# A change to a kernel

A Trainium2 kernel in raw Bass. Each change is traced through the code before it is run; then its result is given, and at the end why.

## The inputs

From the reference program:

~~~python
kernel_name = 'mk_flamingo_gated_d2_seqx_r8_2a051a'
~~~

The reference program's inputs, by name, type and shape:

~~~text
x: float32 [64, 128, 128]
ctx_1024: float32 [64, 77, 128]
mask_BxS2_bf1: bool [64, 77]
g_xattn: float32 [2]
g_ffn: float32 [2]
L0_xattn_Wq: float32 [128, 1024]
L0_xattn_Wk: float32 [128, 1024]
L0_xattn_Wv: float32 [128, 1024]
L0_xattn_Wo: float32 [1024, 128]
L0_xattn_bo: float32 [128]
L0_ffn_W_in: float32 [128, 512]
L0_ffn_b_in: float32 [512]
L0_ffn_W_out: float32 [512, 128]
L0_ffn_b_out: float32 [128]
L1_xattn_Wq: float32 [1024, 128]
L1_xattn_Wkv: float32 [2048, 128]
L1_xattn_Wout: float32 [128, 1024]
L1_xattn_b_out: float32 [128]
L1_ffn_W_fc: float32 [512, 128]
L1_ffn_W_proj: float32 [128, 512]
~~~

## The kernel

This version passes the check below. Parts that the changes do not touch are left out, as marked.

~~~python
from contextlib import ExitStack
import concourse.bass as bass
import concourse.mybir as mybir
F32 = mybir.dt.float32
F32R = mybir.dt.float32r
BF16 = mybir.dt.bfloat16
U8 = mybir.dt.uint8
ALU = mybir.AluOpType
ACT = mybir.ActivationFunctionType
X_AXIS = mybir.AxisListType.X
BATCH, QUERIES, KEYS, CH = 64, 128, 77, 128
HEADS, HEAD_DIM, FF = 16, 64, 512
INNER = HEADS * HEAD_DIM
GROUP = 4
GROUPS = BATCH // GROUP
PAIR = 2 * GROUP
HK = HEADS * KEYS
# ... lines 18 to 21 left out
UNITS = [(0, 6), (6, 12), (12, 16)]
BANKS3 = [(0, 4), (4, 8), (8, CHUNKS)]
TILE_KEYS = 16
TILES = -(-KEYS // TILE_KEYS)
TAIL = KEYS - TILE_KEYS * (TILES - 1)
OCTET = PAIR * KEYS
QUARTERS = 4
# ... lines 29 to 32 left out
CTX = 4
# ... lines 34 to 39 left out
RANGE, SCALE = 4, 3
def wait(engine, sem, value):
    if not isinstance(value, int) or value > 0:
        engine.wait_ge(sem, value)
# ... lines 44 to 57 left out
def load_x(sp, p, w, g):
    wait(sp, p["x_in"][g % 4], 16 * (g // 4))
    rows = slice(g * GROUP, (g + 1) * GROUP)
    sp.dma_start(p["X"][:, rows, :], w["x"][rows].rearrange("b q d -> q b d")).then_inc(p["x_in"][g % 4], 16)
def context_buffers(nc, s, layer):
    c = {"C": s.enter_context(nc.sbuf_tensor(f"C_{layer}", [KEYPAD, CTX, GROUP, CH], F32)),
         "Chi": s.enter_context(nc.sbuf_tensor(f"Chi_{layer}", [128, CTX, KEYCOLS], F32R)),
         "Clo": s.enter_context(nc.sbuf_tensor(f"Clo_{layer}", [128, CTX, KEYCOLS], F32R)),
         "Vhi": s.enter_context(nc.sbuf_tensor(f"Vhi_{layer}", [128, 2, OCTET], F32R)),
         "Vlo": s.enter_context(nc.sbuf_tensor(f"Vlo_{layer}", [128, 2, OCTET], F32R))}
    c["c_in"] = [s.enter_context(nc.semaphore(f"c_in{i}_{layer}")) for i in range(CTX)]
    for n in ("ct_turned", "chi_out", "clo_out", "tiled"):
        c[n] = s.enter_context(nc.semaphore(f"{n}_{layer}"))
    return c
def load_context(sp, c, dram, g):
    sp.dma_start(c["C"][0:KEYS, g % CTX, :, :], dram[g * GROUP:(g + 1) * GROUP].rearrange("b k d -> k b d")
                 ).then_inc(c["c_in"][g % CTX], 16)
def turn_context(nc, p, c, bank, g):
    for b in range(GROUP):
        last = nc.tensor.transpose(bank[:, b * KEYPAD:(b + 1) * KEYPAD], c["C"][0:KEYPAD, g % CTX, b, :],
                                   p["ident"][0:KEYPAD, 0:KEYPAD])
    last.then_inc(c["ct_turned"], 1)
def by_key(x, width):
    return x[:, 0:GROUP * width].rearrange("p (b k) -> p b k", k=width)[:, :, 0:KEYS]
def context_hi(nc, c, bank, g):
    nc.scalar.activation(by_key(c["Chi"][:, g % CTX, :], KEYS), by_key(bank, KEYPAD), ACT.Copy).then_inc(c["chi_out"], 1)
# ... lines 84 to 101 stand in the diff
    turn = "v" if "v" in w["turn"] else "o"
    with ExitStack() as tmp:
        raw = raw_weights(p, w)
        heads_first = tmp.enter_context(nc.sbuf_tensor(f"w_hd_{turn}{layer}", [128, INNER_CHUNKS, 128], F32))
# ... lines 106 to 110 left out
        ctx_banks = [tmp.enter_context(nc.psum_tensor(f"ctx_bank{layer}_{i}", [128, 512], F32)) for i in range(2)]
        if layer == 1:
            m_in, bias_made = tmp.enter_context(nc.semaphore("m_in")), tmp.enter_context(nc.semaphore("bias_made"))
            M8 = tmp.enter_context(nc.sbuf_tensor("M8", [BATCH, KEYS], U8))
            MB = tmp.enter_context(nc.sbuf_tensor("MB", [BATCH, HEADS, KEYS], F32))
        sem = {n: tmp.enter_context(nc.semaphore(f"{n}_{layer}")) for n in
               ("padded", "params_in", "turned", "turned_out", "folded", "hi_done", "lo_done", "gate_done")}
# ... lines 118 to 121 left out
        def _(sp):
            if layer == 0:
                load_weights(sp, p, w, loaded, "vo")
            else:
                sp.dma_start(M8[:, :], w["mask"].rearrange("o (b k) -> (o b) k", k=KEYS)).then_inc(m_in, 16)
            for g in range(CTX):
                sp.wait_ge(sem["padded"], g + 1)
                load_context(sp, ctx, ctx_dram, g)
# ... lines 130 to 139 left out
        def _(pool):
            if layer == 0:
# ... lines 142 to 144 left out
                nc.gpsimd.memset(p["ones"][:, :], 1.0)
                nc.gpsimd.memset(p["onesb"][:, :], 1.0)
                pool.wait_ge(p["const"], 2)
                for m in (p["ident"], p["identb"]):
# ... lines 149 to 155 stand in the diff
            pe.wait_ge(loaded[turn], 16)
            for half in range(2):
                for j in range(4):
                    c = 4 * half + j
# ... lines 160 to 178 stand in the diff
            act.dma_start(borow[:, :], w["bias"].partition_broadcast(128)).then_inc(sem["params_in"], 16)
            for half in range(2):
# ... lines 181 to 194 stand in the diff
        def _(dve):
            for i in range(CTX):
                nc.vector.memset(ctx["C"][:, i, :, :], 0.0).then_inc(sem["padded"], 1)
            if layer == 1:
# ... lines 199 to 208 stand in the diff
                    nc.vector.tensor_tensor(p["Blo"][:, heads, :], banks[2 * half + odd][:, :, :],
                                            p["Bhi"][:, heads, :].bitcast(F32), ALU.subtract).then_inc(sem["lo_done"], 1)
            dve.wait_ge(sem["gate_done"], 1)
            dve.wait_ge(sem["params_in"], 32)
            nc.vector.tensor_scalar(p["gbias"][:, :], borow[:, :], p["gate"][:, 0:1], None, ALU.mult)
def tile_rows(t):
    return 128 if t < TILES - 1 else PAIR * TAIL
def attention(nc, p, layer, ctx, ctx_dram, w, loaded, ffn=None):
    with ExitStack() as s:
        def sb(name, shape, dt=F32):
            return s.enter_context(nc.sbuf_tensor(f"{name}_{layer}", shape, dt))
        def ps(name, shape):
            return s.enter_context(nc.psum_tensor(f"{name}_{layer}", shape, F32))
        def sem(name):
            handle = s.enter_context(nc.semaphore(f"{name}_{layer}"))
            if layer == 0:
                p["spent"].append(handle.num)
            return handle
        Chi, Clo, Vhi, Vlo = ctx["Chi"], ctx["Clo"], ctx["Vhi"], ctx["Vlo"]
        G = sb("G", [128, 2, GROUP, HEADS, KEYS])
# ... lines 229 to 232 left out
        E = [sb(f"E{i}", [128, HEADS, KEYS]) for i in range(2)]
        PN = [sb(f"PN{i}", [128, HK]) for i in range(2)]
        XN = sb("XN", [128, GROUP, CH])
        XT = sb("XT", [128, 2, GROUP, QUERIES])
        BN = sb("BN", [128, GROUP, 6])
# ... lines 238 to 240 left out
        MX = sb("MX", [128, HEADS])
        SM = sb("SM", [128, HEADS])
        RC = sb("RC", [128, 2, HEADS])
# ... lines 244 to 250 left out
        hd = {n: (E[i][:, :, :].rearrange("p h k -> p (h k)")[:, 0:INNER] if layer == 0 else raw[n]
                  ).rearrange("p (j c) -> p j c", c=CH) for i, n in enumerate("qk")}
        live = CH if layer == 0 else CH - 1
        c_in, ct_turned, chi_out, clo_out, tiled = (ctx[n] for n in ("c_in", "ct_turned", "chi_out", "clo_out", "tiled"))
        if layer == 1:
# ... lines 256 to 261 stand in the diff
        v_in = [sem(f"v_in{i}") for i in range(VRING)]
        p_turned, p_out = sem("p_turned"), sem("p_out")
        out_ready, x_done, xb_done = sem("out_ready"), sem("x_done"), sem("xb_done")
        bn_done, mv_done, ve_done, rs_done, xn_done = sem("bn_done"), sem("mv_done"), sem("ve_done"), sem("rs_done"), sem("xn_done")
        xt_turned, xt_out = sem("xt_turned"), sem("xt_out")
        bn2_done, mv2_done, ve2_done = sem("bn2_done"), sem("mv2_done"), sem("ve2_done")
# ... lines 268 to 277 left out
        FIRST = BLOCKS + HEADS
        SCALED, ROUNDED = 4, 5
        OCTETS = BATCH // PAIR
        def products(t):
            keys = [("key", (t % GROUP) * 4 + j) for j in range(4)] if t // GROUP + 1 < GROUPS else []
            octet, n = t // PAIR + 1, t % PAIR
            start = octet * BLOCKS + sum(PLAN[:n])
            values = [("value", start + j) for j in range(PLAN[n])] if octet < OCTETS else []
            out = []
            for j in range(4):
                out += keys[j:j + 1] + values[j:j + 1]
            return out
# ... lines 290 to 295 stand in the diff
        def _(sp):
            def send(v):
                octet, t, q = v // BLOCKS, v % BLOCKS // QUARTERS, v % QUARTERS
# ... lines 299 to 301 left out
            def fetch(t):
                octet, b = t // PAIR, t % PAIR
# ... lines 304 to 306 left out
                wait(sp, out_ready, t - VRING + 1)
                for n in range(TILES):
                    keys = TILE_KEYS if n < TILES - 1 else TAIL
                    sp.dma_start(V[t % VRING][0:8 * keys, n, :], p["values"][octet % 2, n, :, b * keys:(b + 1) * keys, :]
                                 ).then_inc(v_in[t % VRING], 16)
            def place_bias(g):
                sp.dma_start(G[CH - 1:CH, g % 2, :, :, :].rearrange("o b h k -> o (b h k)"),
                             p["bias"][g * GROUP:(g + 1) * GROUP, :].rearrange("b n -> (b n)").unsqueeze(0)
# ... lines 315 to 326 left out
            for t in range(BATCH):
# ... lines 328 to 333 left out
                if t % GROUP == 0 and group + CTX < GROUPS:
                    sp.wait_ge(ct_turned, group + 1)
# ... lines 336 to 339 left out
                if t % PAIR == 0 and t // PAIR >= 1:
                    for back in range(VRING):
                        last = t - 1 - back
                        sp.wait_ge(v_in[last % VRING], 16 * TILES * (last // VRING + 1))
# ... lines 344 to 351 left out
        def _(pe):
# ... lines 353 to 373 left out
            def turn_weight(n, half):
                step = 2 * "qk".index(n) + half
                pe.wait_ge(loaded[n], 16)
                wait(pe, w_turned_out, step - 1)
# ... lines 378 to 381 left out
            def fold(half):
# ... lines 383 to 387 left out
                for j in range(4):
                    for odd in range(2):
                        rows = slice(64 * odd, 64 * odd + 64)
                        last = nc.tensor.matmul(fold_banks[half][odd][:, j, :], hd["k"][rows, 4 * half + j, :],
                                                hd["q"][rows, 4 * half + j, :], start=True, stop=True)
                last.then_inc(folded, 1)
            def later_context(g):
# ... lines 395 to 403 stand in the diff
                if n == 13:
                    fold(0)
                if n == 15:
# ... lines 407 to 412 left out
            for n in range(BLOCKS, FIRST):
                wait(pe, first_out[n % 2], n // 2 - 1)
# ... lines 415 to 419 left out
            def slot(t):
                half, b, group = (t // GROUP) % 2, t % GROUP, t // GROUP
                cur, prev = t < BATCH, t >= 1
                nxt = cur and group + 1 < GROUPS
                todo = products(t) if cur else []
                def produce(j):
                    if j < len(todo):
                        kind, which = todo[j]
                        m = MADE[t] + j
                        wait(pe, made_out, m - 1)
                        if kind == "key":
                            if b == 0:
                                pe.wait_ge(chi_out, group + 2)
                                pe.wait_ge(clo_out, group + 2)
                            make_keys(pP[m % 2], group + 1, which).then_inc(made, 1)
                        else:
                            if t % PAIR == 0:
                                pe.wait_ge(tiled, 8 * (which // BLOCKS + 1))
                            make_values(pP[m % 2], which).then_inc(made, 1)
                def scores(u):
                    if not cur:
                        return
                    if u == 0 and b == 0:
                        pe.wait_ge(xt_out, group + 1)
                        wait(pe, made_out, MADE[t])
                    wait(pe, shifted, (t - 1) * 3 + u + 1)
                    h0, h1 = UNITS[u]
                    out = pS[u][:, 0:(h1 - h0) * KEYS]
                    if layer == 1 and u == 0 and b == 0:
                        pe.wait_ge(bias_in[half], 16 * (group // 2 + 1))
                    nc.tensor.matmul(out, XT[:, half, b, :], G[:, half, b, h0:h1, :].rearrange("p h k -> p (h k)"),
                                     start=True, stop=True).then_inc(score_ready, 1)
                def chunk(c):
                    n, hh = c // 2, c % 2
                    rows = 128 if n < TILES - 1 else 8 * TAIL
                    return n, hh, 256 * n + rows * hh, rows
                def turn_probs(n):
                    if not prev:
                        return
                    c0, c1 = BANKS3[n]
                    if n < 2:
# ... lines 461 to 467 stand in the diff
                                                   p["ident"][:, :])
                    last.then_inc(p_turned, 1)
                def weigh(n):
# ... lines 471 to 473 left out
                    if n == 0:
                        wait(pe, x_done, t - 1)
                        pe.wait_ge(v_in[(t - 1) % VRING], 16 * TILES * ((t - 1) // VRING + 1))
# ... lines 477 to 489 left out
                if b == 2 and nxt:
                    wait(pe, x_done, t - 1)
                    turn_x(group + 1)
                if b == 3 and cur and group + CTX < GROUPS:
                    wait(pe, x_done, t - 1)
                    pe.wait_ge(c_in[group % CTX], 16 * (group // CTX + 2))
                    turn_context(nc, p, ctx, pO, group + CTX)
                if layer == 0 and t == 5:
                    pe.wait_ge(x_done, t - 1)
# ... lines 499 to 502 left out
                if layer == 0 and t == 17:
                    pe.wait_ge(x_done, t - 1)
# ... lines 505 to 515 left out
                if prev:
                    if b == 2 and nxt:
                        pe.wait_ge(xt_out, group + 2)
                    if b == 3 and cur and group + CTX < GROUPS:
                        pe.wait_ge(chi_out, group + CTX + 1)
# ... lines 521 to 538 left out
        def _(act):
# ... lines 540 to 546 left out
            def values_out(bank, v):
                rows = tile_rows(v % BLOCKS // QUARTERS)
                wait(act, sent[v % RING], 16 * (v // RING))
# ... lines 550 to 553 left out
            def fold_hi(half):
                act.wait_ge(folded, half + 1)
                for odd in range(2):
                    nc.scalar.activation(p["Ahi"][:, places(0, half, odd), :], fold_banks[half][odd], ACT.Copy,
                                         scale=HEAD_DIM ** -0.5).then_inc(ahi_out, 1)
# ... lines 559 to 567 left out
            for g in range(2, CTX):
                act.wait_ge(ct_turned, g + 1)
# ... lines 570 to 574 left out
            def slot(t):
                b, group = t % GROUP, t // GROUP
                cur, prev = t < BATCH, t >= 1
                nxt = cur and group + 1 < GROUPS
                todo = products(t) if cur else []
                def produced(j):
                    if j < len(todo):
                        kind, which = todo[j]
                        m = MADE[t] + j
                        if b == 0 and j == 0:
                            wait(act, score_ready, t * 3)
# ... lines 586 to 590 left out
                def exps(u):
                    if cur:
                        h0, h1 = UNITS[u]
                        act.wait_ge(shifted, t * 3 + u + 1)
                        e = E[t % 2][:, h0:h1, :]
                        nc.scalar.activation(e, e, ACT.Exp).then_inc(exp_done, 1)
                def probs_out(n):
                    if prev:
                        c0, c1 = BANKS3[n]
                        rows = 128 if n < 2 else 8 * TAIL
                        act.wait_ge(p_turned, (t - 1) * 3 + n + 1)
                        if n == 0:
                            wait(act, out_ready, t - 1)
# ... lines 604 to 611 left out
                if b == 3 and cur and group + CTX < GROUPS:
                    act.wait_ge(ct_turned, group + CTX + 1)
                    act.wait_ge(tiled, 4 * (group + 1))
# ... lines 615 to 640 left out
        def _(dve):
            def statistics(g):
                if layer == 0:
                    dve.wait_ge(p["x_in"][g % 4], 16 * (g // 4 + 1))
                for b in range(GROUP):
                    last = nc.vector.bn_stats(BN[:, b, :], p["X"][:, g * GROUP + b, :])
                last.then_inc(bn_done, 1)
                dve.wait_ge(bn_done, g + 1)
                for b in range(GROUP):
                    last = nc.vector.bn_aggr(MV[:, b, :], BN[:, b, :])
                last.then_inc(mv_done, 1)
                dve.wait_ge(mv_done, g + 1)
                wait(dve, rs_done, g)
                nc.vector.tensor_scalar(VE[:, :], MV[:, :, 1], EPS, None, ALU.add).then_inc(ve_done, 1)
            def normalise(g):
                dve.wait_ge(rs_done, g + 1)
                wait(dve, xt_turned, g)
                for b in range(GROUP):
# ... lines 659 to 676 stand in the diff
            if layer == 1:
                nc.vector.memset(XN[:, :, live:CH], 1.0).then_inc(one_done, 1)
            def fold_lo(half):
                for odd in range(2):
                    dve.wait_ge(ahi_out, 2 * half + odd + 1)
                    heads = places(0, half, odd)
                    nc.vector.scalar_tensor_tensor(
                        out=p["Alo"][:, heads, :], in0=fold_banks[half][odd], scalar=HEAD_DIM ** -0.5,
                        in1=p["Ahi"][:, heads, :].bitcast(F32), op0=ALU.mult, op1=ALU.subtract).then_inc(alo_out, 1)
            for n in range(1, BLOCKS, 2):
                dve.wait_ge(first_made, n + 1)
                rows = tile_rows(n // QUARTERS)
                wait(dve, sent[n % RING], 16 * (n // RING))
# ... lines 690 to 692 left out
                if n == 13:
                    normalise(0)
# ... lines 695 to 698 left out
            for g in range(2, CTX):
                dve.wait_ge(chi_out, g + 1)
                context_lo(nc, ctx, pT[g - 2][:, :, :].rearrange("p j c -> p (j c)"), g)
            for n in range(BLOCKS + 1, FIRST, 2):
                dve.wait_ge(first_made, n + 1)
# ... lines 704 to 709 stand in the diff
                nc.vector.tensor_reduce(AM[:, 0, :], WT[:, :, :], X_AXIS, ALU.max, apply_absolute_value=True)
                nc.vector.tensor_reduce(AM[:, 1, :], WOUT[:, :, :], X_AXIS, ALU.max,
                                        apply_absolute_value=True).then_inc(f_step, 1)
# ... lines 713 to 717 left out
                nc.vector.tensor_scalar(SC[:, :, :], SC[:, :, :], 127.0, None, ALU.mult).then_inc(f_step, 1)
            def round_weights():
# ... lines 720 to 722 left out
                for c in range(FC):
                    nc.vector.tensor_scalar(WOUT[:, c, :], WOUT[:, c, :], SC[:, 1, c:c + 1], ROUND, ALU.mult, ALU.add)
                for c in range(FC):
                    nc.vector.tensor_scalar(WT[:, c, :], WT[:, c, :], SC[:, 0, c:c + 1], ROUND, ALU.mult, ALU.add)
# ... lines 727 to 733 left out
            def slot(t):
                b, group = t % GROUP, t // GROUP
                cur = t < BATCH
                nxt = cur and group + 1 < GROUPS
                def row_max(u):
                    if cur:
                        h0, h1 = UNITS[u]
                        dve.wait_ge(score_ready, t * 3 + u + 1)
                        nc.vector.tensor_reduce(MX[:, h0:h1],
                                                pS[u][:, 0:(h1 - h0) * KEYS].rearrange("p (h k) -> p h k", k=KEYS),
                                                X_AXIS, ALU.max).then_inc(max_done, 1)
                def shift(u):
                    if cur:
                        h0, h1 = UNITS[u]
                        if u == 0:
                            wait(dve, prob_ready, (t - 1) * 3)
# ... lines 750 to 754 left out
                def residual(n):
                    dve.wait_ge(out_ready, n + 1)
                    dve.wait_ge(xb_done, n // GROUP + 1)
                    row = p["X"][:, n, :]
                    nc.vector.scalar_tensor_tensor(out=row, in0=pO[:, 0:CH], scalar=p["gate"][:, 0:1], in1=row,
                                                   op0=ALU.mult, op1=ALU.add).then_inc(x_done, 1)
# ... lines 761 to 766 left out
                if b == 3 and cur and group + CTX < GROUPS:
                    dve.wait_ge(chi_out, group + CTX + 1)
                    context_lo(nc, ctx, pO, group + CTX)
                row_max(2)
                shift(2)
                if b == 0 and nxt:
# ... lines 773 to 790 stand in the diff
                    largest_weights()
                if layer == 0 and t == 11:
                    round_weights()
                if layer == 0 and t == 15:
                    scale_weights()
        @block.gpsimd
        def _(pool):
            def inverse_deviation(g):
                pool.wait_ge(ve_done, g + 1)
                wait(pool, xn_done, g)
                nc.gpsimd.tensor_tensor(RS[:, :], VE[:, :], p["half"][:, 0:GROUP], ALU.pow).then_inc(rs_done, 1)
            def add_bias(g):
                pool.wait_ge(xn_done, g + 1)
                rows = p["X"][:, g * GROUP:(g + 1) * GROUP, :]
# ... lines 805 to 825 stand in the diff
                nc.gpsimd.tensor_tensor(body, body, hd["q"][:, :, CH - 1:CH].to_broadcast([128, INNER_CHUNKS, CH - 1]),
                                        ALU.subtract).then_inc(centred, 1)
            inverse_deviation(0)
            for g in range(2, CTX):
                tile_context(nc, pool, ctx, g)
            add_bias(0)
            for t in range(BATCH):
                b, group = t % GROUP, t // GROUP
                nxt = group + 1 < GROUPS
                if b == 0 and nxt:
                    inverse_deviation(group + 1)
                if b == 2 and nxt:
                    add_bias(group + 1)
                if b == 3 and group + CTX < GROUPS:
# ... lines 840 to 851 stand in the diff
        def sb(name, shape, dt=F32):
            return s.enter_context(nc.sbuf_tensor(name, shape, dt))
        def sem(name):
            return s.enter_context(nc.semaphore("f0_" + name))
# ... lines 856 to 860 left out
        up = sb("up", [128, BATCH])
        down = sb("down", [128, BATCH])
# ... lines 863 to 890 left out
        step_, spread, tanh, scaled, gbias_made, biased = (
            sem(n) for n in ("step", "spread", "tanh", "scaled", "gbias_made", "biased"))
        added, hq_ready, down_ready, x_done = (sem(n) for n in ("added", "hq_ready", "down_ready", "x_done"))
# ... lines 894 to 904 left out
        def _(pool):
            def normalise(g):
                half, rows = g % 2, slice(g * GROUP, (g + 1) * GROUP)
                if g >= 2:
                    pool.wait_ge(xq_ready, g - 1)
                nc.gpsimd.tensor_tensor(XN[half], p["X"][:, rows, :], p["mv"][:, rows, 0:1].to_broadcast([128, GROUP, CH]),
                                        ALU.subtract).then_inc(centred, 1)
                pool.wait_ge(centred, g + 1)
# ... lines 913 to 918 stand in the diff
            for g in range(GROUPS):
                rows = p["X"][:, g * GROUP:(g + 1) * GROUP, :]
                nc.gpsimd.tensor_tensor(rows, rows, gbias[:, :].unsqueeze(1).to_broadcast([128, GROUP, CH]),
                                        ALU.add).then_inc(biased, 1)
        @block.tensor
        def _(pe):
            def across(n):
                nc.tensor.matmul(pX[0][:, 0:128], peak[:, n:n + 1].to_broadcast([128, 128]), p["ident"][:, :],
# ... lines 927 to 932 left out
            pe.wait_ge(step_, RANGE)
            across(0)
            turn(0)
            for g in range(GROUPS):
# ... lines 937 to 940 left out
                for c in range(FC):
                    wait(pe, gelu_done, g * FC + c - FC + 1)
# ... lines 943 to 952 left out
            pe.wait_ge(step_, RANGE + SCALE + 1)
            across(1)
            for g in range(GROUPS):
                if g >= 2:
                    pe.wait_ge(x_done, g - 1)
# ... lines 958 to 968 left out
        def _(act):
# ... lines 970 to 980 left out
            for g in range(GROUPS):
                if g + 1 < GROUPS:
                    high(g + 1)
                for c in range(FC):
                    act.wait_ge(up_ready, g * FC + c + 1)
                    nc.scalar.activation(HID[:, g, c, :], pU[c][:, :], ACT.Gelu, bias=b_in[:, c:c + 1],
                                         scale=in_scale[:, c:c + 1]).then_inc(gelu_done, 1)
# ... lines 988 to 991 left out
        def _(dve):
            count = [0]
            def done(ins):
                count[0] += 1
                ins.then_inc(step_, 1)
                dve.wait_ge(step_, count[0])
# ... lines 998 to 1001 left out
            def quantise(g):
                dve.wait_ge(xn_ready, g + 1)
                wait(dve, xq_turned, g - 1)
                nc.vector.tensor_scalar(XQ[g % 2], XN[g % 2], sx[:, 0:1], ROUND, ALU.mult, ALU.add).then_inc(xq_ready, 1)
# ... lines 1006 to 1016 left out
            done(nc.vector.tensor_tensor(down[:, :], p["mv"][:, :, 0], p["rowmin"][:, :], ALU.subtract))
# ... lines 1018 to 1023 left out
            nc.vector.tensor_scalar(in_scale[:, :], inv[:, 0, :], sx[:, 1:2], None, ALU.mult).then_inc(scaled, 1)
# ... lines 1025 to 1028 left out
            nc.vector.tensor_scalar(gbias[:, :], brow[:, :], gate[:, 0:1], None, ALU.mult).then_inc(gbias_made, 1)
# ... lines 1030 to 1045 left out
            for b in range(GROUP):
                n = slice(128 * b, 128 * b + 128)
                nc.vector.tensor_scalar(HQ[0][:, :, n], HID[:, 0, :, n], sh[:, 0:1], ROUND,
                                        ALU.mult, ALU.add).then_inc(added, 1)
                dve.wait_ge(added, b + 2)
                nc.vector.tensor_scalar(HQ[0][:, :, n], HQ[0][:, :, n], ROUND, None, ALU.subtract).then_inc(hq_ready, 1)
            def quantise_hidden(g):
                if g >= 2:
                    dve.wait_ge(down_ready, g - 1)
                nc.vector.tensor_scalar(HQ[g % 2][:, :, :], HID[:, g, :, :], sh[:, 0:1], ROUND,
                                        ALU.mult, ALU.add).then_inc(added, 1)
# ... lines 1057 to 1059 left out
            def residual(g):
# ... lines 1061 to 1063 left out
                nc.vector.scalar_tensor_tensor(out=rows, in0=pD[g % 2][:, :], scalar=small[:, 0:1], in1=rows,
                                               op0=ALU.mult, op1=ALU.add).then_inc(x_done, 1)
# ... lines 1066 to 1074 left out
def spiking_ffn(nc, p, w, out_dram):
    with ExitStack() as s:
        def sb(name, shape, dt=F32):
            return s.enter_context(nc.sbuf_tensor("s_" + name, shape, dt))
        def ps(name, shape):
            return s.enter_context(nc.psum_tensor("s_" + name, shape, F32))
        def sem(name):
            return s.enter_context(nc.semaphore("s_" + name))
# ... lines 1083 to 1134 left out
        def _(pe):
            def turn(g):
                pe.wait_ge(xn_done, g + 1)
                wait(pe, xlo_out, g)
# ... lines 1139 to 1141 left out
            def up(g, half):
                pe.wait_ge(xhi_out, g + 1)
                pe.wait_ge(xlo_out, g + 1)
                for c in range(FC):
                    wait(pe, relu_done, g * FC + (c + 1 - FC))
# ... lines 1147 to 1162 left out
            def count(g, half, i):
                wait(pe, o_ready, g)
# ... lines 1165 to 1224 left out
        def _(dve):
# ... lines 1226 to 1246 left out
            def store(g, half, i):
# ... lines 1248 to 1250 left out
                nc.vector.scalar_tensor_tensor(
                    out=O[half][:, :, :].rearrange("p b d -> p (b d)"), in0=pC[:, :], scalar=gate[:, 0:1],
                    in1=p["X"][:, bass.ds(g * GROUP, GROUP), :].rearrange("p b d -> p (b d)"),
                    op0=ALU.mult, op1=ALU.add).then_inc(o_ready, 1)
# ... lines 1255 to 1279 left out
        def _(pool):
            def centre(g):
                wait(pool, xn_done, g)
                nc.gpsimd.tensor_tensor(XC[:, :, :], p["X"][:, bass.ds(g * GROUP, GROUP), :],
                                        p["mv"][:, bass.ds(g * GROUP, GROUP), 0:1].to_broadcast([128, GROUP, CH]),
                                        ALU.subtract).then_inc(xc_done, 1)
            def normalise(g):
                pool.wait_ge(xc_done, g + 1)
                wait(pool, xt_turned, g)
                nc.gpsimd.tensor_tensor(XN[:, :, :], XC[:, :, :],
                                        p["rs"][:, bass.ds(g * GROUP, GROUP)].unsqueeze(2).to_broadcast([128, GROUP, CH]),
                                        ALU.mult).then_inc(xn_done, 1)
# ... lines 1292 to 1312 left out
def program(nc, a, out):
    with ExitStack() as s:
        def sb(name, shape, dt=F32):
            return s.enter_context(nc.sbuf_tensor(name, shape, dt))
        p = {
            "X": sb("X", [128, BATCH, CH]), "ident": sb("ident", [128, 128]), "identb": sb("identb", [128, 128], BF16),
# ... lines 1319 to 1321 left out
            "x_in": [s.enter_context(nc.semaphore(f"x_in{c}")) for c in range(4)],
            "stored": [s.enter_context(nc.semaphore(f"stored{i}")) for i in range(2)],
            "const": s.enter_context(nc.semaphore("const")),
# ... lines 1325 to 1336 left out
        def folded(layer, ffn=None):
            with ExitStack() as f:
                for n in ("Ahi", "Alo", "Bhi", "Blo"):
                    p[n] = f.enter_context(nc.sbuf_tensor(f"{n}{layer}", [128, HEADS, 128], F32R))
                ctx = context_buffers(nc, f, layer)
# ... lines 1342 to 1346 left out
        with ExitStack() as f:
            ffn = {"W_in": a["L0_ffn_W_in"], "b_in": a["L0_ffn_b_in"], "W_out": a["L0_ffn_W_out"],
                   "b_out": a["L0_ffn_b_out"], "gate": a["g_ffn"][0:1],
                   "WIN": f.enter_context(nc.sbuf_tensor("WIN", [128, FF], BF16)),
                   "WOUT": f.enter_context(nc.sbuf_tensor("WOUT", [128, FC, CH], F32)),
                   "inv": f.enter_context(nc.sbuf_tensor("inv", [128, 2, FC], F32))}
# ... lines 1353 to 1373 left out
~~~

## The check

Each version is built for the chip and then run in the instruction-level simulator with its race detector on. The run must end, and the outputs must be finite and agree with the reference within bounds. A version can fail by a data race, a semaphore race, a deadlock, NaN or inf, wrong values, a read of memory that it has not written, or a refusal by the build. The simulator fills memory that was never written with NaN and refuses most reads of bytes that still belong to an earlier tile. The race detector takes semaphore waits and drains, with what follows from them, as order. Queue order serves between TensorE's matmuls and transposes, except in the row-tile case below; on another engine it does not order a compute instruction's write after an earlier compute instruction's read, whatever the distance. It also counts as data races, when nothing orders them, two engines on one PSUM bank and 32-partition quadrant, reads included; two matmuls from different row tiles of one tiling mode into one bank and quadrant; and two Pool instructions in which different Q7 cores both read or both write the same 16 partitions, the cores being counted from each operand's start partition. A wait on an engine's compute instruction covers its earlier compute instructions. Most reads of SBUF or PSUM bytes last written under another tensor's name are refused, padding included.

## Change 1, to the kernel above

~~~diff
--- before.py
+++ after.py
@@ -84,18 +84,20 @@
 def context_lo(nc, c, bank, g):
     nc.vector.tensor_tensor(by_key(c["Clo"][:, g % CTX, :], KEYS), by_key(bank, KEYPAD),
                             by_key(c["Chi"][:, g % CTX, :], KEYS).bitcast(F32), ALU.subtract).then_inc(c["clo_out"], 1)
-def tile_context(nc, pool, c, g):
+def tile_context(nc, pool, c, g, parts="body tail"):
     pool.wait_ge(c["chi_out"], g + 1)
     pool.wait_ge(c["clo_out"], g + 1)
     side, first, split = (g // 2) % 2, GROUP * (g % 2), TILE_KEYS * (TILES - 1)
     for whole, tiled in ((c["Chi"], c["Vhi"]), (c["Clo"], c["Vlo"])):
         rows = by_key(whole[:, g % CTX, :], KEYS).bitcast(F32)
-        body = tiled[:, side, 0:PAIR * split].rearrange("p (t b k) -> p t b k", b=PAIR, k=TILE_KEYS)
-        nc.gpsimd.tensor_copy(body[:, :, first:first + GROUP, :],
-                              rows[:, :, 0:split].rearrange("p b (t k) -> p t b k", k=TILE_KEYS)
-                              ).then_inc(c["tiled"], 1)
-        tail = tiled[:, side, PAIR * split:OCTET].rearrange("p (b k) -> p b k", k=TAIL)
-        nc.gpsimd.tensor_copy(tail[:, first:first + GROUP, :], rows[:, :, split:KEYS]).then_inc(c["tiled"], 1)
+        if "body" in parts:
+            body = tiled[:, side, 0:PAIR * split].rearrange("p (t b k) -> p t b k", b=PAIR, k=TILE_KEYS)
+            nc.gpsimd.tensor_copy(body[:, :, first:first + GROUP, :],
+                                  rows[:, :, 0:split].rearrange("p b (t k) -> p t b k", k=TILE_KEYS)
+                                  ).then_inc(c["tiled"], 1)
+        if "tail" in parts:
+            tail = tiled[:, side, PAIR * split:OCTET].rearrange("p (b k) -> p b k", k=TAIL)
+            nc.gpsimd.tensor_copy(tail[:, first:first + GROUP, :], rows[:, :, split:KEYS]).then_inc(c["tiled"], 1)
 def places(n, half, odd):
     return slice(8 * half + odd, 8 * half + 8, 2) if n == 0 else slice(2 * odd + half, HEADS, 4)
 def fold_weights(nc, p, layer, w, loaded, ctx, ctx_dram):
@@ -149,7 +151,7 @@
                     nc.gpsimd.affine_select(out=m[:, :], in_=m[:, :], compare_op=ALU.not_equal, fill=1.0, base=0,
                                             pattern=[[-1, 128]], channel_multiplier=1).then_inc(p["const"], 1)
             for g in range(2):
-                tile_context(nc, pool, ctx, g)
+                tile_context(nc, pool, ctx, g, "body")
         @block.tensor
         def _(pe):
             pe.wait_ge(p["const"], 4)
@@ -160,19 +162,19 @@
                     last = nc.tensor.transpose(turn_banks[half][:, j, :], raw[turn][:, 128 * c:128 * c + 128],
                                                p["ident"][:, :])
                 last.then_inc(sem["turned"], 1)
-            for g in range(2):
-                pe.wait_ge(ctx["c_in"][g], 16)
-                turn_context(nc, p, ctx, ctx_banks[g], g)
             for n in "vo":
                 pe.wait_ge(loaded[n], 16)
-            pe.wait_ge(sem["turned_out"], 2)
             for half in range(2):
+                pe.wait_ge(sem["turned_out"], half + 1)
                 for j in range(4):
                     for odd in range(2):
                         rows = slice(64 * odd, 64 * odd + 64)
                         last = nc.tensor.matmul(banks[2 * half + odd][:, j, :], hd["v"][rows, 4 * half + j, :],
                                                 hd["o"][rows, 4 * half + j, :], start=True, stop=True)
                 last.then_inc(sem["folded"], 1)
+            for g in range(2):
+                pe.wait_ge(ctx["c_in"][g], 16)
+                turn_context(nc, p, ctx, ctx_banks[g], g)
         @block.scalar
         def _(act):
             act.dma_start(gcol[:, :], w["gate"].partition_broadcast(128)).then_inc(sem["params_in"], 16)
@@ -181,14 +183,15 @@
                 act.wait_ge(sem["turned"], half + 1)
                 nc.scalar.activation(heads_first[:, 4 * half:4 * half + 4, :], turn_banks[half][:, :, :],
                                      ACT.Copy).then_inc(sem["turned_out"], 1)
-            for g in range(2):
-                act.wait_ge(ctx["ct_turned"], g + 1)
-                context_hi(nc, ctx, ctx_banks[g], g)
             for half in range(2):
                 act.wait_ge(sem["folded"], half + 1)
                 for odd in range(2):
                     nc.scalar.activation(p["Bhi"][:, places(1, half, odd), :], banks[2 * half + odd][:, :, :],
                                          ACT.Copy).then_inc(sem["hi_done"], 1)
+                if half == 0:
+                    for g in range(2):
+                        act.wait_ge(ctx["ct_turned"], g + 1)
+                        context_hi(nc, ctx, ctx_banks[g], g)
             act.wait_ge(sem["params_in"], 32)
             nc.scalar.activation(p["gate"][:, :], gcol[:, :], ACT.Tanh).then_inc(sem["gate_done"], 1)
         @block.vector
@@ -199,10 +202,11 @@
                 dve.wait_ge(m_in, 16)
                 nc.vector.tensor_scalar(MB[:, :, :], M8[:, :].unsqueeze(1).to_broadcast([BATCH, HEADS, KEYS]),
                                         MASKED, -MASKED, ALU.mult, ALU.add).then_inc(bias_made, 1)
-            for g in range(2):
-                dve.wait_ge(ctx["chi_out"], g + 1)
-                context_lo(nc, ctx, ctx_banks[g], g)
             for half in range(2):
+                if half == 1:
+                    for g in range(2):
+                        dve.wait_ge(ctx["chi_out"], g + 1)
+                        context_lo(nc, ctx, ctx_banks[g], g)
                 for odd in range(2):
                     dve.wait_ge(sem["hi_done"], 2 * half + odd + 1)
                     heads = places(1, half, odd)
@@ -256,6 +260,7 @@
             bias_in, one_done = [sem("bias_in0"), sem("bias_in1")], sem("one_done")
         score_ready, max_done, shifted, exp_done = sem("score_ready"), sem("max_done"), sem("shifted"), sem("exp_done")
         sum_done, recip_done, prob_ready = sem("sum_done"), sem("recip_done"), sem("prob_ready")
+        last_ready = sem("last_ready")
         made, made_out, first_made = sem("made"), sem("made_out"), sem("first_made")
         first_out = [sem("first_out0"), sem("first_out1")]
         sent = [sem(f"sent{i}") for i in range(RING)]
@@ -290,6 +295,18 @@
         MADE = [0]
         for t in range(BATCH):
             MADE.append(MADE[-1] + len(products(t)))
+        def probabilities(t, n):
+            k0, k1 = ((0, 32), (32, 64), (64, KEYS))[n]
+            e = E[t % 2][:, :, k0:k1]
+            out = PN[t % 2][:, HEADS * k0:HEADS * k1]
+            if n < 2:
+                e = e.rearrange("p h (t k) -> p t h k", k=TILE_KEYS)
+                out = out.rearrange("p (t h k) -> p t h k", h=HEADS, k=TILE_KEYS)
+                scale = RC[:, t % 2, :].unsqueeze(1).unsqueeze(3).to_broadcast([128, 2, HEADS, TILE_KEYS])
+            else:
+                out = out.rearrange("p (h k) -> p h k", k=TAIL)
+                scale = RC[:, t % 2, :].unsqueeze(2).to_broadcast([128, HEADS, TAIL])
+            return out, e, scale
         def sends(n, i):
             return sum(1 for v in range(n) if v % RING == i)
         @block.sync
@@ -395,9 +412,11 @@
                 pe.wait_ge(alo_out, 2)
                 pe.wait_ge(c_in[g], 16)
                 turn_context(nc, p, ctx, pT[g - 2][:, :, :].rearrange("p j c -> p (j c)"), g)
-            pe.wait_ge(tiled, 8)
+            pe.wait_ge(tiled, 4)
             for n in range(BLOCKS):
                 wait(pe, first_out[n % 2], n // 2 - 1)
+                if n == QUARTERS * (TILES - 1):
+                    pe.wait_ge(tiled, 8)
                 make_values(first_banks[n % 4], n).then_inc(first_made, 1)
                 if layer == 0 and n in (4, 6, 8, 10):
                     turn_weight("q" if n < 8 else "k", n // 2 % 2)
@@ -461,7 +480,10 @@
                         wait(pe, p_out, (t - 1) * 3 + n - 1 if n else (t - 1) * 3)
                     else:
                         pe.wait_ge(p_out, (t - 1) * 3 + 1)
-                    pe.wait_ge(prob_ready, (t - 1) * 3 + n + 1)
+                    if t < BATCH:
+                        pe.wait_ge(prob_ready, (t - 1) * 3 + n + 1)
+                    else:
+                        pe.wait_ge(last_ready, n + 1)
                     for c in range(c0, c1):
                         _, _, start, rows = chunk(c)
                         last = nc.tensor.transpose(pT[n % 2][0:rows, c - c0, :], PN[(t - 1) % 2][:, start:start + rows],
@@ -659,18 +681,18 @@
                     last = nc.vector.tensor_scalar(XN[:, b, 0:live], p["X"][:, g * GROUP + b, 0:live], MV[:, b, 0:1],
                                                    RS[:, b:b + 1], ALU.subtract, ALU.mult)
                 last.then_inc(xn_done, 1)
-            def statistics_after(g):
-                rows = slice(g * GROUP, (g + 1) * GROUP)
-                for b in range(GROUP):
-                    last = nc.vector.bn_stats(BN[:, b, :], p["X"][:, g * GROUP + b, :])
+            def statistics_after(n, first, stop):
+                rows = slice(first, stop)
+                for t in range(first, stop):
+                    last = nc.vector.bn_stats(BN[:, t % GROUP, :], p["X"][:, t, :])
                 last.then_inc(bn2_done, 1)
-                dve.wait_ge(bn2_done, g + 1)
-                for b in range(GROUP):
-                    last = nc.vector.bn_aggr(p["mv"][:, g * GROUP + b, :], BN[:, b, :])
+                dve.wait_ge(bn2_done, n + 1)
+                for t in range(first, stop):
+                    last = nc.vector.bn_aggr(p["mv"][:, t, :], BN[:, t % GROUP, :])
                 last.then_inc(mv2_done, 1)
                 if layer == 0:
                     nc.vector.tensor_reduce(p["rowmax"][:, rows], p["X"][:, rows, :], X_AXIS, ALU.max)
-                dve.wait_ge(mv2_done, g + 1)
+                dve.wait_ge(mv2_done, n + 1)
                 nc.vector.tensor_scalar(p["rs"][:, rows], p["mv"][:, rows, 1], EPS, None, ALU.add).then_inc(ve2_done, 1)
                 if layer == 0:
                     nc.vector.tensor_reduce(p["rowmin"][:, rows], p["X"][:, rows, :], X_AXIS, ALU.min)
@@ -704,6 +726,12 @@
                 nc.vector.tensor_copy(G[0:live, 0, :, n - BLOCKS, :],
                                       first_banks[n % 4][0:live, 0:KEYCOLS].rearrange("p (b k) -> p b k", k=KEYS)
                                       ).then_inc(first_out[1], 1)
+            def normalise_last(n):
+                t = BATCH - 1
+                if n == 0:
+                    dve.wait_ge(p_turned, (t - 1) * 3)
+                out, e, scale = probabilities(t, n)
+                nc.vector.tensor_tensor(out, e, scale, ALU.mult).then_inc(last_ready, 1)
             def largest_weights():
                 WOUT, count = ffn["WOUT"], 0
                 dve.wait_ge(f_copied, 1)
@@ -773,18 +801,28 @@
                     statistics(group + 1)
                 if b == 1 and nxt:
                     normalise(group + 1)
-                if b == 2 and t >= GROUP and cur:
+                if b == 2 and t >= GROUP and nxt:
                     dve.wait_ge(x_done, group * GROUP)
-                    statistics_after(group - 1)
+                    statistics_after(group - 1, (group - 1) * GROUP, group * GROUP)
                 if cur:
-                    dve.wait_ge(exp_done, (t + 1) * 3)
-                    nc.vector.tensor_reduce(SM[:, :], E[t % 2][:, :, :], X_AXIS, ALU.add).then_inc(sum_done, 1)
+                    parts = UNITS if t >= BATCH - GROUP else [(0, HEADS)]
+                    for n, (h0, h1) in enumerate(parts):
+                        dve.wait_ge(exp_done, t * 3 + (n + 1 if len(parts) == 3 else 3))
+                        last = nc.vector.tensor_reduce(SM[:, h0:h1], E[t % 2][:, h0:h1, :], X_AXIS, ALU.add)
+                    last.then_inc(sum_done, 1)
                     dve.wait_ge(sum_done, t + 1)
                     nc.vector.reciprocal(RC[:, t % 2, :], SM[:, :]).then_inc(recip_done, 1)
-                else:
+                if t == BATCH - 1:
+                    dve.wait_ge(recip_done, BATCH)
+                    for n in range(3):
+                        normalise_last(n)
+                if not cur:
+                    statistics_after(GROUPS - 2, BATCH - 2 * GROUP, BATCH - GROUP)
+                    dve.wait_ge(x_done, BATCH - 1)
+                    statistics_after(GROUPS - 1, BATCH - GROUP, BATCH - 1)
                     residual(BATCH - 1)
                     dve.wait_ge(x_done, BATCH)
-                    statistics_after(GROUPS - 1)
+                    statistics_after(GROUPS, BATCH - 1, BATCH)
             for t in range(BATCH + 1):
                 slot(t)
                 if layer == 0 and t == 7:
@@ -805,21 +843,14 @@
                 nc.gpsimd.tensor_tensor(rows, rows, p["gbias"][:, :].unsqueeze(1).to_broadcast([128, GROUP, CH]),
                                         ALU.add).then_inc(xb_done, 1)
             def normalise(t, n):
-                k0, k1 = ((0, 32), (32, 64), (64, KEYS))[n]
-                e = E[t % 2][:, :, k0:k1]
-                out = PN[t % 2][:, HEADS * k0:HEADS * k1]
-                if n < 2:
-                    e = e.rearrange("p h (t k) -> p t h k", k=TILE_KEYS)
-                    out = out.rearrange("p (t h k) -> p t h k", h=HEADS, k=TILE_KEYS)
-                    scale = RC[:, t % 2, :].unsqueeze(1).unsqueeze(3).to_broadcast([128, 2, HEADS, TILE_KEYS])
-                else:
-                    out = out.rearrange("p (h k) -> p h k", k=TAIL)
-                    scale = RC[:, t % 2, :].unsqueeze(2).to_broadcast([128, HEADS, TAIL])
+                out, e, scale = probabilities(t, n)
                 nc.gpsimd.tensor_tensor(out, e, scale, ALU.mult).then_inc(prob_ready, 1)
             def deviation_after(g):
                 rows = slice(g * GROUP, (g + 1) * GROUP)
-                pool.wait_ge(ve2_done, g + 1)
+                pool.wait_ge(ve2_done, g + 1 if g < GROUPS - 1 else g + 2)
                 nc.gpsimd.tensor_tensor(p["rs"][:, rows], p["rs"][:, rows], p["half"][:, 0:GROUP], ALU.pow)
+            for g in range(2):
+                tile_context(nc, pool, ctx, g, "tail")
             if layer == 1:
                 pool.wait_ge(loaded["q"], 16)
                 body = hd["q"][:, :, 0:CH - 1]
@@ -840,12 +871,14 @@
                     later = (group + CTX) // 2
                     wait(pool, made, MADE[PAIR * (later - 2)])
                     tile_context(nc, pool, ctx, group + CTX)
-                pool.wait_ge(recip_done, t + 1)
-                wait(pool, p_turned, (t - 1) * 3)
-                for n in range(3):
-                    normalise(t, n)
-                if b == 2 and group >= 1:
+                if t < BATCH - 1:
+                    pool.wait_ge(recip_done, t + 1)
+                    wait(pool, p_turned, (t - 1) * 3)
+                    for n in range(3):
+                        normalise(t, n)
+                if b == 2 and group >= 1 and nxt:
                     deviation_after(group - 1)
+            deviation_after(GROUPS - 2)
             deviation_after(GROUPS - 1)
 def quantised_ffn(nc, p, w, next_w, next_loaded, spiking):
     with ExitStack() as s:
@@ -913,6 +946,7 @@
                 nc.gpsimd.tensor_tensor(XN[half], XN[half], p["rs"][:, rows].unsqueeze(2).to_broadcast([128, GROUP, CH]),
                                         ALU.mult).then_inc(xn_ready, 1)
             nc.gpsimd.sem_clear(range(min(p["spent"]), max(p["spent"]) + 1))
+            pool.wait_ge(step_, RANGE - 1)
             for g in range(GROUPS):
                 normalise(g)
             pool.wait_ge(gbias_made, 1)
~~~

### Trace

1. Hunks in order.
 - `tile_context` gains `parts`: Vhi/Vlo columns, `tiled`.
 - Fold Pool: only "body" for g 0, 1.
 - Fold PE: folds move before `turn_context`, with `turned_out` at half + 1; `banks`, `ctx_banks`.
 - Fold Act: `context_hi` moves after half 0.
 - Fold DVE: `context_lo` moves before half 1.
 - New semaphore `last_ready`; new helper `probabilities` over E, PN, RC.
 - Attention PE: `tiled` 4, then 8 at block 16; `turn_probs` of slot 64 waits `last_ready`.
 - DVE: `statistics_after(n, first, stop)`, `normalise_last`, a split row sum for t >= 60, a new ending.
 - Pool: "tail" copies at the start, t = 63 skipped, `deviation_after` counts moved.
 - FFN Pool: a wait on `step_` for RANGE - 1 = 3.

2. Counts of `tiled`. The fold does hi and lo bodies for g = 0, 1: 2 × 2 = 4. Attention adds 4 tails: 8. Groups 2 and 3 then add 4 each: 12, 16. TILES = 5 and TAIL = 13, so QUARTERS * (TILES - 1) = 16, and `tile_rows(n // QUARTERS)` shows blocks 16 to 19 are the tail tile. `pe.wait_ge(tiled, 8)` stands before block 16, so no tail column is read early. Later octets wait for `8 * (which // BLOCKS + 1)`, 16 for octet 1, which is reached after group 3.

3. Can Act overwrite Chi slot 0 before the tail copy has read it? At t = 3 Act waits `tiled` for 4 * (0 + 1) = 4. That formerly meant all of group 0; it now means only the two groups' bodies. By itself it no longer protects the tails. But Act first has `act.wait_ge(ct_turned, group + CTX + 1)` = 5, and PE issues that transpose in slot 3, after its own wait for `tiled` 8. All four tails are therefore behind `ct_turned` 5. DVE's Clo write waits `chi_out` 5, so it follows too. At t = 7 the value is 8, at t = 11 it is 12, both correct for groups 1 and 2. Closed by `ct_turned`.

4. Fold order on PE: fold 0 waits `turned_out` 1. Act's first copy fills `heads_first` chunks 0 to 3, and fold 0 uses chunks 4 * 0 + j. Fold 1 waits 2 and uses chunks 4 to 7. Fold 0 may now run while Act still reads `turn_banks[1]`; it writes `banks[0]` and `banks[1]`. The declaration of `turn_banks` is left out; four banks, two turn banks and two ctx banks would be eight, the Trainium skill's count for PSUM. No printed line shows an alias. The two row halves still go to different banks.

5. Fold cycle check. PE: turns, fold 0, fold 1, contexts; it waits only for `const`, `turned_out`, loads and `c_in`. Act: `folded` 1, Bhi half 0, then `ct_turned` 1, 2, then `folded` 2. DVE: `hi_done` 1, 2, then `chi_out` 1, 2, then `hi_done` 3, 4. SP's `padded` is raised at the start of DVE. Pool waits `chi_out`, `clo_out`. No edge returns. DVE reads `ctx_banks[g]` only after `chi_out` g + 1, so Act is off that bank; `banks` are read by DVE after `hi_done`.

6. Split sums, t = 60 to 63. Does the write to SM[:, 0:6] overtake `reciprocal(t-1)`'s read of SM? The first wait is only `exp_done` 3t + 1. That exp waits `shifted` 3t + 1, an increment by a DVE instruction later in DVE's program than `reciprocal(t-1)`. A wait on it covers that reciprocal, and DVE waits on the exp. The write is ordered. Each slice of E is covered by its own exp: n + 1 matches units (0,6), (6,12), (12,16). `sum_done` on the last reduce covers all three before the reciprocal.

7. DVE normalise at t = 63. It waits `recip_done` 64, since DVE order alone does not make RC visible by the skill's vector page. PN[1] was last used by t = 61; its transposes run in PE slot 62 and end at `p_turned` 61 * 3 + 3 = 186, which is (63 - 1) * 3. That also puts Pool's old write of PN[1] behind. PE slot 64 waits `last_ready` 1, 2, 3. Printed waits on `prob_ready` reach at most 189 (slot 63, n = 2); Pool makes 63 * 3 = 189. No printed wait needs 192.

8. Operands of that `tensor_tensor`: SBUF fp32, three free dims (2, 16, 16) against a broadcast, or (16, 13). The vector page's tensor_tensor layout has three 3-D patterns, and an operand's partitions are counted apart. Both inputs start at partition 0, so the quadrant hang does not arise.

9. Statistics. The in-loop calls now run for groups 1 to 14, with n = 0 to 13. Slot 64 calls n = 14 (56..59), 15 (60..62), 16 (63). The waits `bn2_done` n + 1 and `mv2_done` n + 1 give 15, 16, 17, consecutive. BN is rewritten only after `mv2_done` of the previous call; BN[3] holds row 63.

10. Are X rows 56 to 59 settled before call 14, which has no direct `x_done` wait? By slot 63 PE has waited `x_done` 62 in `weigh`, and DVE in slot 64 must take an out value of that slot to make residual 62. Where residual 62 is called is left out, but `dve.wait_ge(x_done, BATCH - 1)` requires it before, and PE's slot 64 `wait(pe, x_done, t - 1)` = 63 agrees. Even without that call, slot 63's `score_ready` chain lies behind PE slot 62's weigh, which waited `x_done` 61. Rows to 60 are covered. Call 15 has the explicit wait 63, call 16 the wait 64.

11. Pool deviations: groups 1 to 14 give g = 0 to 13 with waits up to 14; then g = 14 waits 15 and g = 15 waits 17, which includes rows 60..62 and 63. `p["rs"]` columns do not overlap with DVE's later writes. Pool's last wait needs residual 63, which needs PE slot 64 and `last_ready`; none of those waits for Pool's tail. No cycle.

12. FFN: Pool waits `step_` 3 before `normalise(0)`. `done` increments and waits on DVE alone, so the count has one source. The first steps work on mv, rowmax and rowmin; some of those lines are left out, but the printed user of Pool's output, `quantise`, needs `sx`, and PE's `across(0)` comes only at step 4. No printed line makes steps 1 to 3 need Pool. `last_ready` joins `spent` through `sem`, so it is cleared with the others; the total of semaphores cannot be formed.

13. Weighing: no fault follows from the printed lines. The riskiest new access is Pool's late tail read of Chi slot 0 against Act's refill at t = 3, since the `tiled` threshold lost its meaning; `act.wait_ge(ct_turned, group + CTX + 1)` behind PE's `pe.wait_ge(tiled, 8)` closes it. What remains open is in left-out lines: `turn_banks`, early FFN steps and the semaphore total. The forecast is a pass.

Verdict before the run: it passes the check (chance of passing: 86 in 100).

### Result

The version passed the check. It also gave the right result on a Trainium2 chip.

## Why change 1 passed

A near version failed with a semaphore race:

~~~text
SemaphoreRace: DVE (I-9259) increments semaphore 138:prob_ready_0 from 189 to 190 and is not ordered after PE (I-5437)'s wait for it >= 189, which can be met by Pool (I-9824) (incremented it to 189) and also by this update: on hardware the wait may pass after either.
~~~

From that version to this one:

~~~diff
--- before.py
+++ after.py
@@ -261,4 +261,5 @@
         score_ready, max_done, shifted, exp_done = sem("score_ready"), sem("max_done"), sem("shifted"), sem("exp_done")
         sum_done, recip_done, prob_ready = sem("sum_done"), sem("recip_done"), sem("prob_ready")
+        last_ready = sem("last_ready")
         made, made_out, first_made = sem("made"), sem("made_out"), sem("first_made")
         first_out = [sem("first_out0"), sem("first_out1")]
@@ -480,5 +481,8 @@
                     else:
                         pe.wait_ge(p_out, (t - 1) * 3 + 1)
-                    pe.wait_ge(prob_ready, (t - 1) * 3 + n + 1)
+                    if t < BATCH:
+                        pe.wait_ge(prob_ready, (t - 1) * 3 + n + 1)
+                    else:
+                        pe.wait_ge(last_ready, n + 1)
                     for c in range(c0, c1):
                         _, _, start, rows = chunk(c)
@@ -728,5 +732,5 @@
                     dve.wait_ge(p_turned, (t - 1) * 3)
                 out, e, scale = probabilities(t, n)
-                nc.vector.tensor_tensor(out, e, scale, ALU.mult).then_inc(prob_ready, 1)
+                nc.vector.tensor_tensor(out, e, scale, ALU.mult).then_inc(last_ready, 1)
             def largest_weights():
                 WOUT, count = ffn["WOUT"], 0
~~~

The easiest place to break is the handover of t = 63 from Pool to DVE. Pool's `normalise` runs for t = 0 to 62 and raises `prob_ready` to 63 * 3 = 189. PE's slot 63 waits for exactly 189 at n = 2, before it transposes the tail columns of PN[0].

In the near version `normalise_last` also raised `prob_ready`. Its printed waits are `recip_done` 64 and `p_turned` 186. PE reaches 186 with slot 62's last `turn_probs`, and `recip_done` is DVE's own count, behind slot 63's scores; by the message, neither wait puts DVE behind PE's wait for 189. That wait could be met by Pool's third product of t = 62, or by DVE's increment while Pool's was still missing.

The message names this: DVE (I-9259), likely `normalise_last(0)`, makes 189 into 190, unordered after PE (I-5437), likely slot 63's n = 2 wait. The rule behind the message: an increment that could also meet a wait must be ordered after that wait or after the increments that the wait counted.

`.then_inc(last_ready, 1)` gives DVE its own semaphore, and PE's `pe.wait_ge(last_ready, n + 1)` serves slot 64 alone. In the printed lines each semaphore then has one incrementing engine, and PE waits for 1 to 3 on `last_ready` and for at most 189 on `prob_ready`. What the near version does on a chip: not run.

The trace in hindsight. Step 7 decided it: its counts recompute as 63 * 3 = 189 from Pool, 186 for `p_turned`, and 1, 2, 3 on `last_ready`. It did not say what the separate semaphore cures here, namely that an unordered DVE increment of `prob_ready` could meet PE's wait for 189. The closing step ranked the late tail read of Chi highest instead; that closure holds through `ct_turned` 5 behind PE's `tiled` 8.

Step 10 placed residual 62 in slot 64, which rests on a left-out call. Steps 4 and 12 left `turn_banks`, the early FFN steps and the semaphore total open; the pass shows that the build and the checker found no fault there.

To carry over. When the last iteration of a producer moves to another engine, check whether its increment of the old semaphore is ordered, for every earlier wait that it could also meet, after that wait or after the increments that the wait counted; matching final counts do not show that.
